# A change to a kernel

A Trainium2 kernel in raw Bass. Each change is traced through the code before it is run; then its result is given, and at the end why.

## The inputs

From the reference program:

~~~python
kernel_name = 'mk_macaron_d1_jaxref_r8_edc369'
_drawn_inputs = setup_inputs
def setup_inputs(seed: int=0):
    np.random.seed(seed)
    _w = jnp.asarray
    def _L0_attn_setup():
        import jax, jax.numpy as jnp
        import numpy as np
        D_MODEL = 128
        NUM_HEADS = 16
        B, S = (1, 512)
        key = jax.random.key(seed)
        kx, kq, kk, kv, ko = jax.random.split(key, 5)
        std = (1.0 / D_MODEL) ** 0.5
        def trunc(k):
            return std * jax.random.truncated_normal(k, -3.0, 3.0, (D_MODEL, D_MODEL), dtype=jnp.float32)
        return {'x': jax.random.normal(kx, (B, S, D_MODEL), dtype=jnp.float32), 'W_Q': trunc(kq), 'W_K': trunc(kk), 'W_V': trunc(kv), 'W_O': trunc(ko)}
    _L0_attn_in = _L0_attn_setup()
    def _L0_ffn_setup():
        import jax, jax.numpy as jnp
        import numpy as np
        NUM_EXPERTS = 8
        TOP_K = 2
        def _swiglu(x, w1, w2, w3):
            return jax.nn.silu(x @ w1) * (x @ w3) @ w2
        key = jax.random.key(seed)
        ks = jax.random.split(key, 9)
        B, S, D, H, E = (1, 128, 128, 128, NUM_EXPERTS)
        std = 0.02
        return {'x': jax.random.normal(ks[0], (B, S, D), jnp.float32), 'router_w': jax.random.normal(ks[1], (D, E), jnp.float32) * std, 'expert_bias': jnp.zeros((E,), jnp.float32), 'w1': jax.random.normal(ks[2], (E, D, H), jnp.float32) * std, 'w2': jax.random.normal(ks[3], (E, H, D), jnp.float32) * std, 'w3': jax.random.normal(ks[4], (E, D, H), jnp.float32) * std, 'sw1': jax.random.normal(ks[5], (D, H), jnp.float32) * std, 'sw2': jax.random.normal(ks[6], (H, D), jnp.float32) * std, 'sw3': jax.random.normal(ks[7], (D, H), jnp.float32) * std}
    _L0_ffn_in = _L0_ffn_setup()
    _d = {'L0_attn_x': _L0_attn_in['x'], 'L0_attn_W_Q': _L0_attn_in['W_Q'], 'L0_attn_W_K': _L0_attn_in['W_K'], 'L0_attn_W_V': _L0_attn_in['W_V'], 'L0_attn_W_O': _L0_attn_in['W_O'], 'L0_ffn_router_w': _L0_ffn_in['router_w'], 'L0_ffn_expert_bias': _L0_ffn_in['expert_bias'], 'L0_ffn_w1': _L0_ffn_in['w1'], 'L0_ffn_w2': _L0_ffn_in['w2'], 'L0_ffn_w3': _L0_ffn_in['w3'], 'L0_ffn_sw1': _L0_ffn_in['sw1'], 'L0_ffn_sw2': _L0_ffn_in['sw2'], 'L0_ffn_sw3': _L0_ffn_in['sw3']}
    _x0 = _d['L0_attn_x']
    _d['L0_attn_x'] = jax.random.normal(jax.random.fold_in(jax.random.key(seed), 1), (32, 256, 128), dtype=_x0.dtype)
    del _x0
    return _d
def setup_inputs(seed=0):
    import zlib
    import numpy as np
    out = dict(_drawn_inputs(seed))
    spreads = {'L0_ffn_expert_bias': (0.0, 0.8)}
    factors = {'L0_ffn_router_w': 8.0,
     'L0_ffn_w1': 8.0,
     'L0_ffn_w2': 8.0,
     'L0_ffn_w3': 8.0,
     'L0_ffn_sw1': 8.0,
     'L0_ffn_sw2': 8.0,
     'L0_ffn_sw3': 8.0}
    for name, (base, spread) in spreads.items():
        noise = np.random.default_rng([zlib.crc32(name.encode()), seed]).standard_normal(out[name].shape)
        drawn = base * np.exp(spread * noise) if base else spread * noise
        out[name] = jnp.asarray(drawn.astype(out[name].dtype))
    for name, factor in factors.items():
        out[name] = (out[name] * factor).astype(out[name].dtype)
    return out
~~~

## The kernel

This version passes the check below. Parts that the changes do not touch are left out, as marked.

~~~python
import math
from contextlib import ExitStack
import concourse.bass as bass
from concourse import mybir
ALU = mybir.AluOpType
ACT = mybir.ActivationFunctionType
AX = mybir.AxisListType
F32 = mybir.dt.float32
F16 = mybir.dt.float16
BF16 = mybir.dt.bfloat16
P = 128
SEQ = 256
TILES = 4
CHUNK = TILES * P
CHUNKS = 32 * SEQ // CHUNK
EXPERTS = 8
STEPS = EXPERTS + 1
LAG = 3
LN_EPS = 1e-5
HEADS = 16
HEAD = P // HEADS
GROUPS = 4
ROWS = P // GROUPS
MAX_ROW = 3 * HEAD
SCALE = float(HEAD) ** -0.5
UNITS = 4
FAR = 1e30
GATE_PARTS = (0, 2, 7, 12, 17, 20)
GATE_STEPS = GATE_PARTS[-1]
DMA = 16
def run_pairs(eng, chunk):
    chunk(0, 0)
    chunk(1, 1)
    with eng.Fori(1, CHUNKS // 2 - 1) as pair:
        chunk(pair * 2, 0)
        chunk(pair * 2 + 1, 1)
    chunk(CHUNKS - 2, 0)
    chunk(CHUNKS - 1, 1)
def is_first(c):
    return isinstance(c, int) and c == 0
def is_last(c):
    return isinstance(c, int) and c == CHUNKS - 1
def exists(c):
    return not isinstance(c, int) or 0 <= c < CHUNKS
def wait_count(eng, sem, value):
    if not isinstance(value, int) or value > 0:
        eng.wait_ge(sem, value)
LN_STEPS = 2 * TILES
def norm_stats(dve, nc, c, x, buf, step, scaled):
    base = c * LN_STEPS
    wait_count(dve, scaled, c)
    for t in range(TILES):
        nc.vector.bn_stats(buf["stats"][:, t, :], x[:, c * TILES + t, :]).then_inc(step, 1)
    dve.wait_ge(step, base + TILES)
    nc.vector.memset(buf["spare"][:, :], 0.0)
    for t in range(TILES):
        nc.vector.bn_aggr(buf["moments"][:, t, :], buf["stats"][:, t, :]).then_inc(step, 1)
def norm_root(pool, nc, c, buf, step, rooted):
    pool.wait_ge(step, (c + 1) * LN_STEPS)
    nc.gpsimd.tensor_tensor(buf["var_eps"][:, :], buf["moments"][:, :, 1], buf["eps"][:, :], ALU.add).then_inc(rooted, 1)
    pool.wait_ge(rooted, 2 * c + 1)
    nc.gpsimd.tensor_tensor(buf["rstd"][:, :], buf["var_eps"][:, :], buf["power"][:, :], ALU.pow).then_inc(rooted, 1)
def norm_scale(dve, nc, c, x, buf, rooted, scaled):
    dve.wait_ge(rooted, 2 * c + 2)
    for t in range(TILES):
        last = nc.vector.tensor_scalar(buf["xn"][:, t, :], x[:, c * TILES + t, :], buf["moments"][:, t, 0:1],
                                       buf["rstd"][:, t:t + 1], ALU.subtract, ALU.mult)
    last.then_inc(scaled, 1)
def ffn_phase(nc, x, consts, w, phase, x_dram, out):
    with ExitStack() as ctx:
        def sb(name, shape, dt):
            return ctx.enter_context(nc.sbuf_tensor(f"{name}_{phase}", shape, dt))
        def bank(name):
            return ctx.enter_context(nc.psum_tensor(f"{name}_{phase}", [P, CHUNK], F32))
        def sem(name):
            return ctx.enter_context(nc.semaphore(f"{name}_{phase}"))
# ... lines 77 to 91 left out
        yt = sb("yt", [P, CHUNK], F32)
        gate_t = [sb(f"gate_t{s}", [2 * EXPERTS, CHUNK], F16) for s in range(2)]
        g = {n: sb(n, [P, TILES, EXPERTS], F32) for n in
             ("shifted", "expd", "score", "biased", "hit", "rank", "first", "rest", "second", "gate")}
        top = {n: sb(n, [P, TILES], F32) for n in ("peak", "total", "inverse", "best1", "who1", "best2", "who2")}
        gate_parts = sb("gate_parts", [P, TILES, 2 * EXPERTS], F16)
        a_bank = [bank(f"a{s}") for s in range(2)]
        b_bank = [bank(f"b{s}") for s in range(2)]
        gate_bank, y_bank, t_bank, r_bank = bank("gate_b"), bank("y_b"), bank("t_b"), bank("r_b")
        logits = r_bank[:, 0:TILES * EXPERTS].rearrange("p (t e) -> p t e", e=EXPERTS)
        gate_tp = r_bank[0:2 * EXPERTS, 256:512].bitcast(F16)
        ln_rooted = sem("ln_rooted")
        x_loaded = [sem(f"x_loaded{s}") for s in range(2)]
        ln_step, ln_done, xt_done, xhi_done, xlo_done = (
            sem(n) for n in ("ln_step", "ln_done", "xt_done", "xhi_done", "xlo_done"))
        logits_done, gate_step, expd_done, gates_done, gate_tp_done, gate_t_done = (
            sem(n) for n in ("logits_done", "gate_step", "expd_done", "gates_done", "gate_tp_done", "gate_t_done"))
        a_done, b_done, silu_done, prod_done, gate_b_done, h_done = (
            sem(n) for n in ("a_done", "b_done", "silu_done", "prod_done", "gate_b_done", "h_done"))
# ... lines 111 to 114 left out
        def _(sp):
            if x_dram is not None:
                src = x_dram.rearrange("(c p) d -> p c d", p=P)
                for c in range(CHUNKS):
                    wait_count(sp, x_loaded[c % 2], c // 2 * DMA)
                    sp.dma_start(x[:, c * TILES:(c + 1) * TILES, :],
                                 src[:, c * TILES:(c + 1) * TILES, :]).then_inc(x_loaded[c % 2], DMA)
            if out is not None:
                dst = out.rearrange("(c p) d -> p c d", p=P)
                with sp.Fori(0, CHUNKS) as c:
                    sp.wait_ge(x_added, c + 1)
                    sp.dma_start(dst[:, bass.ds(c * TILES, TILES), :],
                                 x[:, bass.ds(c * TILES, TILES), :]).then_inc(stored, DMA)
                sp.wait_ge(stored, CHUNKS * DMA)
        @block.vector
        def _(dve):
            def norm(c, slot):
                if x_dram is not None:
                    dve.wait_ge(x_loaded[slot], ((c - slot) // 2 + 1) * DMA if isinstance(c, int)
                                else (c - slot) * (DMA // 2) + DMA)
                norm_stats(dve, nc, c, x, buf, ln_step, ln_done)
            def scale(c):
                wait_count(dve, xt_done, c)
                norm_scale(dve, nc, c, x, buf, ln_rooted, ln_done)
            def split_x(c, slot):
                dve.wait_ge(xhi_done, c + 1)
                nc.vector.tensor_tensor(xt_lo[slot][:, :], t_bank[:, :], xt_hi[slot][:, :],
                                        ALU.subtract).then_inc(xlo_done, 1)
            def gates(c, part):
                first, last = GATE_PARTS[part], GATE_PARTS[part + 1]
                if part > 0:
                    dve.wait_ge(gate_step, c * GATE_STEPS + first)
                done = [first]
                def then(ins):
                    done[0] += 1
                    ins.then_inc(gate_step, 1)
                    if done[0] < last:
                        dve.wait_ge(gate_step, c * GATE_STEPS + done[0])
                def wide(v):
                    return v[:, :].unsqueeze(2).to_broadcast([P, TILES, EXPERTS])
                bias = consts["bias"][:, :].unsqueeze(1).to_broadcast([P, TILES, EXPERTS])
                order = consts["order"][:, :].unsqueeze(1).to_broadcast([P, TILES, EXPERTS])
                if part == 0:
                    dve.wait_ge(logits_done, c + 1)
                    then(nc.vector.tensor_reduce(top["peak"][:, :], logits, AX.X, ALU.max))
                    then(nc.vector.tensor_tensor(g["shifted"][:, :, :], logits, wide(top["peak"]), ALU.subtract))
                if part == 1:
                    dve.wait_ge(expd_done, c + 1)
                    then(nc.vector.tensor_reduce(top["total"][:, :], g["expd"][:, :, :], AX.X, ALU.add))
                    then(nc.vector.reciprocal(top["inverse"][:, :], top["total"][:, :]))
                    then(nc.vector.tensor_tensor(g["score"][:, :, :], g["expd"][:, :, :], wide(top["inverse"]),
                                                 ALU.mult))
                    then(nc.vector.tensor_tensor(g["biased"][:, :, :], g["score"][:, :, :], bias, ALU.add))
                    then(nc.vector.tensor_reduce(top["best1"][:, :], g["biased"][:, :, :], AX.X, ALU.max))
                if part == 2:
                    then(nc.vector.tensor_tensor(g["hit"][:, :, :], g["biased"][:, :, :], wide(top["best1"]),
                                                 ALU.is_equal))
                    then(nc.vector.tensor_tensor(g["rank"][:, :, :], g["hit"][:, :, :], order, ALU.mult))
                    then(nc.vector.tensor_reduce(top["who1"][:, :], g["rank"][:, :, :], AX.X, ALU.max))
                    then(nc.vector.tensor_tensor(g["first"][:, :, :], g["rank"][:, :, :], wide(top["who1"]),
                                                 ALU.is_equal))
                    then(nc.vector.scalar_tensor_tensor(g["rest"][:, :, :], g["first"][:, :, :], -FAR,
                                                        g["biased"][:, :, :], ALU.mult, ALU.add))
                if part == 3:
                    then(nc.vector.tensor_reduce(top["best2"][:, :], g["rest"][:, :, :], AX.X, ALU.max))
                    then(nc.vector.tensor_tensor(g["hit"][:, :, :], g["rest"][:, :, :], wide(top["best2"]),
                                                 ALU.is_equal))
                    then(nc.vector.tensor_tensor(g["rank"][:, :, :], g["hit"][:, :, :], order, ALU.mult))
                    then(nc.vector.tensor_reduce(top["who2"][:, :], g["rank"][:, :, :], AX.X, ALU.max))
                    then(nc.vector.tensor_tensor(g["second"][:, :, :], g["rank"][:, :, :], wide(top["who2"]),
                                                 ALU.is_equal))
                if part == 4:
                    then(nc.vector.tensor_tensor(g["hit"][:, :, :], g["first"][:, :, :], g["second"][:, :, :],
                                                 ALU.add))
                    then(nc.vector.tensor_tensor(g["gate"][:, :, :], g["hit"][:, :, :], g["score"][:, :, :],
                                                 ALU.mult))
                    wait_count(dve, gate_tp_done, c)
                    then(nc.vector.tensor_copy(gate_parts[:, :, 0:EXPERTS], g["gate"][:, :, :]))
                    dve.wait_ge(gate_step, c * GATE_STEPS + done[0])
                    nc.vector.tensor_tensor(gate_parts[:, :, EXPERTS:2 * EXPERTS], g["gate"][:, :, :],
                                            gate_parts[:, :, 0:EXPERTS], ALU.subtract).then_inc(gates_done, 1)
                assert done[0] == last
            def swiglu(c, slot, e):
                n, k = c * STEPS + e, (slot + e) % 2
                dve.wait_ge(silu_done, n + 1)
                dve.wait_ge(b_done, n + 1)
                wait_count(dve, hhi_done, n - 2)
                wait_count(dve, hlo_done, n - 2)
                if e == 0:
                    nc.vector.tensor_tensor(h[e % 3][:, :], silu[k][:, :], b_bank[k][:, :], ALU.mult).then_inc(prod_done, 1)
                    return
                gated = c * EXPERTS + e - 1
                wait_count(dve, h_done, gated)
                nc.vector.tensor_tensor(prod[:, :], silu[k][:, :], b_bank[k][:, :], ALU.mult).then_inc(prod_done, 1)
                dve.wait_ge(prod_done, n + 1)
                dve.wait_ge(gate_b_done, gated + 1)
                nc.vector.tensor_tensor(h[e % 3][:, :], prod[:, :], gate_bank[:, :], ALU.mult).then_inc(h_done, 1)
            def residual(c):
                dve.wait_ge(y_tok_done, c + 1)
                nc.vector.tensor_tensor(x[:, bass.ds(c * TILES, TILES), :], x[:, bass.ds(c * TILES, TILES), :],
                                        t_bank[:, :].rearrange("p (t d) -> p t d", d=P), ALU.add).then_inc(x_added, 1)
            def chunk(c, slot):
                for e in range(STEPS):
                    swiglu(c, slot, e)
                    if e == 0 and not is_last(c):
                        split_x(c + 1, 1 - slot)
                    if e in (2, 3, 4, 5, 6) and not is_last(c):
                        gates(c + 1, e - 2)
                    if e == 4 and not is_first(c):
                        residual(c - 1)
                    if e == 6 and exists(c + 2):
                        norm(c + 2, slot)
                    if e == 7 and exists(c + 2):
                        scale(c + 2)
            norm(0, 0)
            scale(0)
            split_x(0, 0)
            norm(1, 1)
            scale(1)
            for part in range(len(GATE_PARTS) - 1):
                gates(0, part)
            run_pairs(dve, chunk)
            residual(CHUNKS - 1)
        @block.tensor
        def _(pe):
            def turn_x(c):
                pe.wait_ge(ln_done, c + 1)
                wait_count(pe, x_added, c - 2)
                for t in range(TILES):
                    last = nc.tensor.transpose(t_bank[:, t * P:(t + 1) * P], xn[:, t, :], ident[:, :])
                last.then_inc(xt_done, 1)
            def router(c, slot):
                pe.wait_ge(xhi_done, c + 1)
                pe.wait_ge(xlo_done, c + 1)
                wait_count(pe, gate_t_done, c)
                for t in range(TILES):
                    tile = slice(t * P, (t + 1) * P)
                    pairs = ((xt_hi, w["router_hi"]), (xt_hi, w["router_lo"]), (xt_lo, w["router_hi"]))
                    for i, (xs, ws) in enumerate(pairs):
                        last = nc.tensor.matmul(logits[:, t, :], xs[slot][:, tile], ws[:, :],
                                                start=(i == 0), stop=(i == 2))
                last.then_inc(logits_done, 1)
            def turn_gates(c):
                pe.wait_ge(gates_done, c + 1)
                for t in range(TILES):
                    last = nc.tensor.transpose(gate_tp[:, t * P:(t + 1) * P], gate_parts[:, t, :],
                                               consts["ident16"][:, :])
                last.then_inc(gate_tp_done, 1)
            def up(c, slot, e):
                n, k = c * STEPS + e, (slot + e) % 2
                if e == 0:
                    pe.wait_ge(xhi_done, c + 1)
                    pe.wait_ge(xlo_done, c + 1)
                for dst, name, free, done in ((a_bank, "w1", silu_done, a_done), (b_bank, "w3", prod_done, b_done)):
                    wait_count(pe, free, n - 1)
                    pairs = ((w[name + "_hi"], xt_hi), (w[name + "_lo"], xt_hi), (w[name + "_hi"], xt_lo))
                    for i, (ws, xs) in enumerate(pairs):
                        last = nc.tensor.matmul(dst[k][:, :], ws[:, e, :], xs[slot][:, :], start=(i == 0), stop=(i == 2))
                    last.then_inc(done, 1)
            def spread_gate(c, slot, e):
                if e == 1:
                    pe.wait_ge(gate_t_done, c + 1)
                wait_count(pe, h_done, c * EXPERTS + e - 1)
                nc.tensor.matmul(gate_bank[:, :], select_gate[:, e - 1, :], gate_t[slot][:, :],
                                 start=True, stop=True).then_inc(gate_b_done, 1)
            def down(c, slot, e):
                n, k = c * STEPS + e, e % 3
                pe.wait_ge(hhi_done, n + 1)
                pe.wait_ge(hlo_done, n + 1)
                if e == 0:
                    wait_count(pe, yt_done, c)
                pairs = ((w["w2_hi"], h_hi), (w["w2_lo"], h_hi), (w["w2_hi"], h_lo))
                for i, (ws, hs) in enumerate(pairs):
                    last = nc.tensor.matmul(y_bank[:, :], ws[:, e, :], hs[k][:, :],
                                            start=(e == 0 and i == 0), stop=(e == STEPS - 1 and i == 2))
                last.then_inc(w2_done, 1)
            def turn_y(c):
                pe.wait_ge(yt_done, c + 1)
                pe.wait_ge(xlo_done, min(c + 2, CHUNKS) if isinstance(c, int) else c + 2)
                for t in range(TILES):
                    last = nc.tensor.transpose(t_bank[:, t * P:(t + 1) * P], yt[:, t * P:(t + 1) * P], ident[:, :])
                last.then_inc(y_tok_done, 1)
            def chunk(c, slot):
                for e in range(STEPS):
                    up(c, slot, e)
                    if e > 0:
                        spread_gate(c, slot, e)
                    if e == 0 and not is_last(c):
                        turn_x(c + 1)
                    if e >= LAG:
                        down(c, slot, e - LAG)
                    elif not is_first(c):
                        down(c - 1, 1 - slot, STEPS - LAG + e)
                    if e == 1 and not is_last(c):
                        router(c + 1, 1 - slot)
                    if e == 3 and not is_first(c):
                        turn_y(c - 1)
                    if e == 7 and not is_last(c):
                        turn_gates(c + 1)
            turn_x(0)
            router(0, 0)
            turn_gates(0)
            run_pairs(pe, chunk)
            for e in range(STEPS - LAG, STEPS):
                down(CHUNKS - 1, 1, e)
            turn_y(CHUNKS - 1)
        @block.scalar
        def _(act):
            def split_x(c, slot):
                act.wait_ge(xt_done, c + 1)
                wait_count(act, b_done, (c - 1) * STEPS)
                nc.scalar.activation(xt_hi[slot][:, :], t_bank[:, :], ACT.Copy).then_inc(xhi_done, 1)
            def take_gates(c, slot):
                act.wait_ge(gate_tp_done, c + 1)
                wait_count(act, gate_b_done, (c - 1) * EXPERTS)
                nc.scalar.activation(gate_t[slot][:, :], gate_tp, ACT.Copy).then_inc(gate_t_done, 1)
            def silu_a(c, slot, e):
                n, k = c * STEPS + e, (slot + e) % 2
                act.wait_ge(a_done, n + 1)
                wait_count(act, prod_done, n - 1)
                nc.scalar.activation(silu[k][:, :], a_bank[k][:, :], ACT.Silu).then_inc(silu_done, 1)
            def split_h(c, slot, e):
                n, k = c * STEPS + e, e % 3
                if e == 0:
                    act.wait_ge(prod_done, n + 1)
                else:
                    act.wait_ge(h_done, c * EXPERTS + e)
                wait_count(act, w2_done, n - 2)
                wait_count(act, hlo_done, n - 2)
                nc.scalar.activation(h_hi[k][:, :], h[k][:, :], ACT.Copy).then_inc(hhi_done, 1)
            def take_y(c):
                act.wait_ge(w2_done, (c + 1) * STEPS)
                wait_count(act, y_tok_done, c)
                nc.scalar.activation(yt[:, :], y_bank[:, :], ACT.Copy, scale=0.5).then_inc(yt_done, 1)
            def chunk(c, slot):
                for e in range(STEPS):
                    silu_a(c, slot, e)
                    if e == 0 and not is_last(c):
                        split_x(c + 1, 1 - slot)
                    if e > 0:
                        split_h(c, slot, e - 1)
                    elif not is_first(c):
                        split_h(c - 1, 1 - slot, STEPS - 1)
                    if e == 3 and not is_first(c):
                        take_y(c - 1)
                    if e == 8 and not is_last(c):
                        take_gates(c + 1, 1 - slot)
            split_x(0, 0)
            take_gates(0, 0)
            run_pairs(act, chunk)
            split_h(CHUNKS - 1, 1, STEPS - 1)
            take_y(CHUNKS - 1)
        @block.gpsimd
        def _(pool):
            def expd(c):
                pool.wait_ge(gate_step, c * GATE_STEPS + GATE_PARTS[1])
                nc.gpsimd.tensor_tensor(g["expd"][:, :, :], consts["euler"][:, :, :], g["shifted"][:, :, :],
                                        ALU.pow).then_inc(expd_done, 1)
            def low_part(c, e):
                n, k = c * STEPS + e, e % 3
                pool.wait_ge(hhi_done, n + 1)
                wait_count(pool, w2_done, n - 2)
                nc.gpsimd.tensor_tensor(h_lo[k][:, :], h[k][:, :], h_hi[k][:, :], ALU.subtract).then_inc(hlo_done, 1)
            def chunk(c, slot):
                for e in range(STEPS):
                    low_part(c, e)
                    if e == 1 and not is_last(c):
                        expd(c + 1)
                    if e == 5 and exists(c + 2):
                        norm_root(pool, nc, c + 2, buf, ln_step, ln_rooted)
            norm_root(pool, nc, 0, buf, ln_step, ln_rooted)
            norm_root(pool, nc, 1, buf, ln_step, ln_rooted)
            expd(0)
            run_pairs(pool, chunk)
def split_weights(nc, consts, w, ffn, attn, bias, router):
    with ExitStack() as ctx:
        def sb(name, shape, dt):
            return ctx.enter_context(nc.sbuf_tensor(name, shape, dt))
        def sem(name):
            return ctx.enter_context(nc.semaphore(name))
        raw = {n: sb(f"raw_{n}", [P, STEPS, P], F32) for n in ("w1", "w3", "w2")}
        raw_router = sb("raw_router", [P, EXPERTS], F32)
        raw_attn = {n: sb(f"raw_{n}", [P, P], F32) for n in attn}
        turned_bank = ctx.enter_context(nc.psum_tensor("turned_bank", [P, 4 * P], F32))
        zeros = sb("zeros", [P, P], F32)
        loaded, zeroed, ident_done = sem("w_loaded"), sem("zeroed"), sem("ident_done")
        hi_done, lo_done, turned, tables = sem("w_hi_done"), sem("w_lo_done"), sem("w_turned"), sem("tables")
        loads = 6 + 2 + len(attn)
        names = ("w1", "w3", "w2")
        block = ctx.enter_context(nc.Block())
        @block.sync
        def _(sp):
            for n in names:
                shared, routed = ffn[n]
                sp.dma_start(raw[n][:, 0, :], shared).then_inc(loaded, DMA)
                sp.dma_start(raw[n][:, 1:STEPS, :], routed.rearrange("e d h -> d e h")).then_inc(loaded, DMA)
            sp.dma_start(raw_router[:, :], router).then_inc(loaded, DMA)
            sp.dma_start(consts["bias"][:, :], bias.rearrange("(a e) -> a e", a=1).to_broadcast([P, EXPERTS])
                         ).then_inc(loaded, DMA)
            for n in attn:
                sp.dma_start(raw_attn[n][:, :], attn[n]).then_inc(loaded, DMA)
            sp.wait_ge(loaded, loads * DMA)
        @block.gpsimd
        def _(pool):
            nc.gpsimd.memset(zeros[:, :], 0.0).then_inc(zeroed, 1)
            pool.wait_ge(zeroed, 1)
            nc.gpsimd.affine_select(out=consts["ident"][:, :], in_=zeros[:, :], compare_op=ALU.not_equal, fill=1.0,
                                    base=0, pattern=[[-1, P]], channel_multiplier=1).then_inc(ident_done, 1)
            nc.gpsimd.affine_select(out=consts["causal"][:, :], in_=zeros[:, :], compare_op=ALU.is_ge, fill=-FAR,
                                    base=0, pattern=[[-1, P]], channel_multiplier=1).then_inc(tables, 1)
            nc.gpsimd.memset(consts["eps"][:, :], LN_EPS).then_inc(tables, 1)
            nc.gpsimd.memset(consts["euler"][:, :, :], math.e).then_inc(tables, 1)
            nc.gpsimd.memset(consts["power"][:, :], -0.5).then_inc(tables, 1)
            for e in range(EXPERTS):
                nc.gpsimd.memset(consts["order"][:, e:e + 1], float(EXPERTS - e)).then_inc(tables, 1)
        @block.tensor
        def _(pe):
            pe.wait_ge(loaded, loads * DMA)
            pe.wait_ge(ident_done, 1)
            for i, n in enumerate(attn):
                last = nc.tensor.transpose(turned_bank[:, i * P:(i + 1) * P], raw_attn[n][:, :], consts["ident"][:, :])
            last.then_inc(turned, 1)
        @block.scalar
        def _(act):
            act.wait_ge(loaded, loads * DMA)
            for n in names:
                nc.scalar.activation(w[n + "_hi"][:, :, :], raw[n][:, :, :], ACT.Copy).then_inc(hi_done, 1)
            nc.scalar.activation(w["router_hi"][:, :], raw_router[:, :], ACT.Copy).then_inc(hi_done, 1)
            act.wait_ge(turned, 1)
            nc.scalar.activation(w["attn_hi"][:, :, :], turned_bank[:, :].rearrange("p (i n) -> p i n", n=P),
                                 ACT.Copy).then_inc(hi_done, 1)
        @block.vector
        def _(dve):
            dve.wait_ge(ident_done, 1)
            ident = consts["ident"]
            nc.vector.tensor_copy(consts["ident16"][:, :], ident[:, :]).then_inc(tables, 1)
            nc.vector.tensor_copy(consts["ident_b"][:, :], ident[:, :]).then_inc(tables, 1)
            K = 2 * EXPERTS
            nc.vector.tensor_tensor(consts["select_gate"][:, :, :],
                                    ident[0:K, 0:EXPERTS].unsqueeze(2).to_broadcast([K, EXPERTS, P]),
                                    ident[0:K, EXPERTS:K].unsqueeze(2).to_broadcast([K, EXPERTS, P]),
                                    ALU.add).then_inc(tables, 1)
            for i, n in enumerate(names):
                dve.wait_ge(hi_done, i + 1)
                nc.vector.tensor_tensor(w[n + "_lo"][:, :, :], raw[n][:, :, :], w[n + "_hi"][:, :, :],
                                        ALU.subtract).then_inc(lo_done, 1)
            dve.wait_ge(hi_done, 4)
            nc.vector.tensor_tensor(w["router_lo"][:, :], raw_router[:, :], w["router_hi"][:, :],
                                    ALU.subtract).then_inc(lo_done, 1)
            dve.wait_ge(hi_done, 5)
            nc.vector.tensor_tensor(w["attn_lo"][:, :, :], turned_bank[:, :].rearrange("p (i n) -> p i n", n=P),
                                    w["attn_hi"][:, :, :], ALU.subtract).then_inc(lo_done, 1)
            select_heads(nc, consts, tables)
def select_heads(nc, consts, tables):
    ident = consts["ident"][:, :].rearrange("p (g j d) -> p g j d", g=GROUPS, j=UNITS)
    for name, places in (("sel_q_hi", (0, 1)), ("sel_q_lo", (2,)), ("sel_k_hi", (0, 2)), ("sel_k_lo", (1,))):
        table = consts[name][:, :, :].rearrange("p g (j r) -> p g j r", r=ROWS)
        for place in range(ROWS // HEAD):
            dst = table[:, :, :, place * HEAD:(place + 1) * HEAD]
            if place in places:
                nc.vector.tensor_copy(dst, ident).then_inc(tables, 1)
            else:
                nc.vector.tensor_scalar(dst, ident, 0.0, None, ALU.mult).then_inc(tables, 1)
    nc.vector.tensor_reduce(consts["max_row"][:, :], consts["ident"][:, MAX_ROW:P:ROWS], AX.X,
                            ALU.add).then_inc(tables, 1)
JOBS = ["q", "k", "o10", "o11", "Q0", "K0", "y1", "Q1", "K1", "Q2", "K2", "z1", "Q3", "K3", "v", "m10", "m11",
        "o00", "o01", "y0", "z0", "x", "m00", "m01"]
SHIFT = {n: -2 if n == "x" else -1 if n in ("m00", "m01") or n[0] in "qkQKv" else 1 if n in ("o10", "o11", "y1", "z1")
         else 0 for n in JOBS}
def jobs_of(turn):
    return [n for n in JOBS if exists(turn - SHIFT[n])]
def job_at(c, name):
    if isinstance(c, int):
        turn = c + SHIFT[name]
        n = sum(len(jobs_of(t)) for t in range(-2, turn)) + jobs_of(turn).index(name)
        return n % 2, n // 2
    n = sum(len(jobs_of(t)) for t in range(-2, 1)) + (SHIFT[name] - 1) * len(JOBS) + JOBS.index(name)
    return n % 2, c * (len(JOBS) // 2) + n // 2
JOBS_BEHIND = ((("q", "k"), ("o10", "o11", "Q0", "K0"), ("y1", "Q1", "K1", "Q2", "K2"), ("z1", "Q3", "K3", "v")),
               ((), ("o00", "o01"), ("y0",), ("z0", "x")))
def attention_phase(nc, x, consts, w):
    with ExitStack() as ctx:
        def sb(name, shape, dt):
            return ctx.enter_context(nc.sbuf_tensor(f"{name}_at", shape, dt))
        def bank(name):
            return ctx.enter_context(nc.psum_tensor(f"{name}_at", [P, CHUNK], F32))
        def sem(name):
            return ctx.enter_context(nc.semaphore(f"{name}_at"))
# ... lines 503 to 534 left out
        def take(eng, c, name):
            k, before = job_at(c, name)
            eng.wait_ge(job_written[k], before + 1)
            return job_bank[k], job_taken[k]
        def wait_taken(eng, c, name):
            k, before = job_at(c, name)
            eng.wait_ge(job_taken[k], before + 1)
        def unit_rows(j):
            return slice(ROWS * j, ROWS * (j + 1))
        def turn_jobs(do, c, slot, names):
            for name in names:
                if exists(c - SHIFT[name]):
                    do(c - SHIFT[name], (slot - SHIFT[name]) % 2, name)
        @block.tensor
        def _(pe):
            def begin(c, name):
                k, before = job_at(c, name)
                wait_count(pe, job_taken[k], before)
                return job_bank[k], job_written[k]
            def product(dst, pairs):
                for n, (stationary, moving) in enumerate(pairs):
                    last = nc.tensor.matmul(dst, stationary, moving, start=(n == 0), stop=(n == 2))
                return last
# ... lines 558 to 615 left out
            def scores(c, slot, b, j):
                if j == 0 and b == 0:
                    wait_taken(pe, c, "Q3")
                    wait_taken(pe, c, "K3")
# ... lines 620 to 653 left out
            def weigh(c, slot, b, j):
                unit = c * 2 * UNITS + b * UNITS + j
                if j == 0 and b == 0:
                    wait_taken(pe, c, "v")
                pe.wait_ge(masked, unit * 2 + 2)
# ... lines 659 to 693 left out
        def _(dve):
            def norm(c):
                norm_stats(dve, nc, c, x, buf, ln_step, ln_done)
            def scale(c):
                if not is_first(c):
                    wait_taken(dve, c - 1, "x")
                norm_scale(dve, nc, c, x, buf, ln_rooted, ln_done)
# ... lines 701 to 736 left out
            def maxima(c, b, j):
                for i in range(3):
                    n = c * 24 + b * 12 + 3 * j + i
                    dve.wait_ge(scored, n + 1)
                    src = score_bank[(3 * j + i) % 2][:, :].rearrange("p (h k) -> p h k", k=P if i == 0 else SEQ)
                    dst = (neg_max[:, 0, :, j, MAX_ROW] if i == 0 else neg_max[:, 1, 2 * i - 2:2 * i, j, MAX_ROW])
                    nc.vector.tensor_reduce(dst, src, AX.X, ALU.max, negate=True).then_inc(max_done, 1)
            def turn(c, slot):
                for b in range(2):
                    for j in range(UNITS):
                        if b == 0:
                            maxima(c, 1, j)
                        elif exists(c + 1):
                            maxima(c + 1, 0, j)
                        if b == 1 and j == 1 and exists(c + 2):
                            norm(c + 2)
                        if b == 1 and j == 2 and exists(c + 2):
                            scale(c + 2)
                        turn_jobs(job, c, slot, JOBS_BEHIND[b][j])
# ... lines 756 to 775 left out
        @block.scalar
        def _(act):
            def job(c, slot, name):
                kind = name[0]
                if kind in "Qmoz":
                    return
                if kind == "y":
                    b = int(name[1])
                    if b == 1:
                        wait_taken(act, c, "z0")
                    elif not is_first(c):
                        wait_taken(act, c - 1, "z1")
                src, done = take(act, c, name)
                if kind == "x":
                    nc.scalar.activation(xt_hi[:, :], src[:, :], ACT.Copy).then_inc(xhi_done, 1)
                elif kind in "qk":
                    nc.scalar.activation(part[kind + "_hi"][:, :], src[:, :], ACT.Copy).then_inc(qkhi_done, 1)
                elif kind == "K":
                    nc.scalar.activation(k_pack[slot][:, int(name[1]), :], src[:, :], ACT.Identity,
                                         bias=consts["max_row"][:, :]).then_inc(done, 1)
                elif kind == "v":
                    nc.scalar.activation(v_ones[slot][:, :, :, 0:HEAD],
                                         src[:, :].rearrange("p (t h d) -> p t h d", t=TILES, d=HEAD),
                                         ACT.Copy).then_inc(done, 1)
                elif kind == "y":
                    nc.scalar.activation(yt_hi[:, :], src[:, 0:SEQ], ACT.Copy).then_inc(yhi_done, 1)
            def exponents(c, b, j):
                unit = c * 2 * UNITS + b * UNITS + j
                for i in range(3):
                    act.wait_ge(st_done, unit * 3 + i + 1)
                    if i == 0:
                        wait_count(act, pv_done, unit - 1)
                    nc.scalar.activation(probs[j % 2][:, i, :], prob_bank[i][:, :], ACT.Exp,
                                         scale=SCALE).then_inc(exp_done, 1)
            def take_o(c, b, j):
                unit = c * 2 * UNITS + b * UNITS + j
                act.wait_ge(pv_done, unit + 1)
                nc.scalar.activation(o_t[b][:, j, :], o_bank[:, 0:SEQ], ACT.Copy).then_inc(o_done, 1)
            def turn(c, slot):
                for b in range(2):
                    for j in range(UNITS):
                        exponents(c, b, j)
                        if j > 0:
                            take_o(c, b, j - 1)
                        elif b == 1:
                            take_o(c, 0, UNITS - 1)
                        elif exists(c - 1):
                            take_o(c - 1, 1, UNITS - 1)
                        turn_jobs(job, c, slot, JOBS_BEHIND[b][j])
            act.wait_ge(buffers_set, 1)
            turn_jobs(job, -2, 0, ("x",))
            turn_jobs(job, -1, 1, JOBS[:-3])
            turn_jobs(job, -1, 1, ("x",))
            run_pairs(act, turn)
            take_o(CHUNKS - 1, 1, UNITS - 1)
            turn_jobs(job, CHUNKS, 0, JOBS)
        @block.gpsimd
        def _(pool):
            def mask(c, b, j):
                unit = c * 2 * UNITS + b * UNITS + j
                for i in range(2):
                    pool.wait_ge(exp_done, unit * 3 + 2 + i)
                    pool.sem_inc(mask_begun, 1)
                    p = (probs[j % 2][:, 0:2, :].rearrange("p i (h q) -> p (i h) q", q=SEQ)[:, :, 0:P] if i == 0
                         else probs[j % 2][:, 2, :].rearrange("p (h q) -> p h q", q=P))
                    nc.gpsimd.affine_select(out=p, in_=p, compare_op=ALU.is_ge, fill=0.0, base=0,
                                            pattern=[[0, GROUPS], [1, P]], channel_multiplier=-1).then_inc(masked, 1)
            def turn(c, slot):
                for b in range(2):
                    for j in range(UNITS):
                        mask(c, b, j)
                        if b == 1 and j == 1 and exists(c + 2):
                            norm_root(pool, nc, c + 2, buf, ln_step, ln_rooted)
            norm_root(pool, nc, 0, buf, ln_step, ln_rooted)
            norm_root(pool, nc, 1, buf, ln_step, ln_rooted)
            run_pairs(pool, turn)
def macaron_kernel(nc, L0_attn_x, L0_attn_W_Q, L0_attn_W_K, L0_attn_W_V, L0_attn_W_O, L0_ffn_router_w,
                   L0_ffn_expert_bias, L0_ffn_w1, L0_ffn_w2, L0_ffn_w3, L0_ffn_sw1, L0_ffn_sw2, L0_ffn_sw3, out):
    with ExitStack() as ctx:
        def sb(name, shape, dt):
            return ctx.enter_context(nc.sbuf_tensor(name, shape, dt))
        x = sb("x", [P, CHUNKS * TILES, P], F32)
        consts = {
            "ident": sb("ident", [P, P], F32), "ident16": sb("ident16", [P, P], F16),
            "ident_b": sb("ident_b", [P, P], BF16), "causal": sb("causal", [P, P], BF16),
            "bias": sb("bias", [P, EXPERTS], F32), "order": sb("order", [P, EXPERTS], F32),
            "power": sb("power", [P, TILES], F32), "eps": sb("eps", [P, TILES], F32),
            "euler": sb("euler", [P, TILES, EXPERTS], F32),
            "max_row": sb("max_row", [P, 1], F32),
            "select_gate": sb("select_gate", [2 * EXPERTS, EXPERTS, P], F16),
        }
        for n in ("sel_q_hi", "sel_q_lo", "sel_k_hi", "sel_k_lo"):
            consts[n] = sb(n, [P, GROUPS, P], F16)
        w = {f"{n}_{part}": sb(f"{n}_{part}", [P, STEPS, P], F16)
             for n in ("w1", "w3", "w2") for part in ("hi", "lo")}
        for part in ("hi", "lo"):
            w["router_" + part] = sb("router_" + part, [P, EXPERTS], F16)
            w["attn_" + part] = sb("attn_" + part, [P, 4, P], F16)
        ffn = {"w1": (L0_ffn_sw1, L0_ffn_w1), "w3": (L0_ffn_sw3, L0_ffn_w3), "w2": (L0_ffn_sw2, L0_ffn_w2)}
        attn = {"wq": L0_attn_W_Q, "wk": L0_attn_W_K, "wv": L0_attn_W_V, "wo": L0_attn_W_O}
        x_dram = L0_attn_x.rearrange("b s d -> (b s) d")
        out_dram = out.rearrange("b s d -> (b s) d")
        split_weights(nc, consts, w, ffn, attn, L0_ffn_expert_bias, L0_ffn_router_w)
        ffn_phase(nc, x, consts, w, 0, x_dram, None)
        attention_phase(nc, x, consts, w)
        ffn_phase(nc, x, consts, w, 1, None, out_dram)
_INS = ['L0_attn_x', 'L0_attn_W_Q', 'L0_attn_W_K', 'L0_attn_W_V', 'L0_attn_W_O', 'L0_ffn_router_w',
        'L0_ffn_expert_bias', 'L0_ffn_w1', 'L0_ffn_w2', 'L0_ffn_w3', 'L0_ffn_sw1', 'L0_ffn_sw2', 'L0_ffn_sw3']
_OUTS = [((32, 256, 128), 'float32')]
def kernel(**inputs):
    import numpy as _np
    import concourse.bacc as _bacc
    from concourse import mybir as _mybir
    from concourse.bass_utils import run_bass_kernel_spmd as _run
    nc = _bacc.Bacc("TRN2", target_bir_lowering=False, num_devices=1)
    arrays, args = {}, []
    for name in _INS:
        a = _np.ascontiguousarray(inputs[name])
        arrays[f"in_{name}_dram"] = a
        args.append(nc.dram_tensor(f"in_{name}_dram", a.shape, _mybir.dt.from_np(a.dtype), kind="ExternalInput").ap())
    for i, (shape, dtype) in enumerate(_OUTS):
        dt = _mybir.dt.from_np(_np.dtype(dtype))
        args.append(nc.dram_tensor(f"out_{i}_dram", shape, dt, kind="ExternalOutput").ap())
    macaron_kernel(nc, *args)
    r = _run(nc, [arrays], core_ids=[0])
    got = tuple(r.results[0][f"out_{i}_dram"] for i in range(len(_OUTS)))
    return got[0]
~~~

## The check

Each version is built for the chip and then run in the instruction-level simulator with its race detector on. The run must end, and the outputs must be finite and agree with the reference within bounds. A version can fail by a data race, a semaphore race, a deadlock, NaN or inf, wrong values, a read of memory that it has not written, or a refusal by the build. The simulator fills memory that was never written with NaN and refuses most reads of bytes that still belong to an earlier tile. The race detector takes semaphore waits and drains, with what follows from them, as order. Queue order serves between TensorE's matmuls and transposes, except in the row-tile case below; on another engine it does not order a compute instruction's write after an earlier compute instruction's read, whatever the distance. It also counts as data races, when nothing orders them, two engines on one PSUM bank and 32-partition quadrant, reads included; two matmuls from different row tiles of one tiling mode into one bank and quadrant; and two Pool instructions in which different Q7 cores both read or both write the same 16 partitions, the cores being counted from each operand's start partition. A wait on an engine's compute instruction covers its earlier compute instructions. Most reads of SBUF or PSUM bytes last written under another tensor's name are refused, padding included.

## Change 1, to the kernel above

~~~diff
--- before.py
+++ after.py
@@ -1,4 +1,3 @@
-import math
 from contextlib import ExitStack
 import concourse.bass as bass
 from concourse import mybir
@@ -220,7 +219,7 @@
                         split_x(c + 1, 1 - slot)
                     if e in (2, 3, 4, 5, 6) and not is_last(c):
                         gates(c + 1, e - 2)
-                    if e == 4 and not is_first(c):
+                    if e == 5 and not is_first(c):
                         residual(c - 1)
                     if e == 6 and exists(c + 2):
                         norm(c + 2, slot)
@@ -307,7 +306,7 @@
                         down(c - 1, 1 - slot, STEPS - LAG + e)
                     if e == 1 and not is_last(c):
                         router(c + 1, 1 - slot)
-                    if e == 3 and not is_first(c):
+                    if e == 4 and not is_first(c):
                         turn_y(c - 1)
                     if e == 7 and not is_last(c):
                         turn_gates(c + 1)
@@ -324,6 +323,9 @@
                 act.wait_ge(xt_done, c + 1)
                 wait_count(act, b_done, (c - 1) * STEPS)
                 nc.scalar.activation(xt_hi[slot][:, :], t_bank[:, :], ACT.Copy).then_inc(xhi_done, 1)
+            def expd(c):
+                act.wait_ge(gate_step, c * GATE_STEPS + GATE_PARTS[1])
+                nc.scalar.activation(g["expd"][:, :, :], g["shifted"][:, :, :], ACT.Exp).then_inc(expd_done, 1)
             def take_gates(c, slot):
                 act.wait_ge(gate_tp_done, c + 1)
                 wait_count(act, gate_b_done, (c - 1) * EXPERTS)
@@ -355,21 +357,20 @@
                         split_h(c, slot, e - 1)
                     elif not is_first(c):
                         split_h(c - 1, 1 - slot, STEPS - 1)
-                    if e == 3 and not is_first(c):
+                    if e == 3 and not is_last(c):
+                        expd(c + 1)
+                    if e == 4 and not is_first(c):
                         take_y(c - 1)
                     if e == 8 and not is_last(c):
                         take_gates(c + 1, 1 - slot)
             split_x(0, 0)
+            expd(0)
             take_gates(0, 0)
             run_pairs(act, chunk)
             split_h(CHUNKS - 1, 1, STEPS - 1)
             take_y(CHUNKS - 1)
         @block.gpsimd
         def _(pool):
-            def expd(c):
-                pool.wait_ge(gate_step, c * GATE_STEPS + GATE_PARTS[1])
-                nc.gpsimd.tensor_tensor(g["expd"][:, :, :], consts["euler"][:, :, :], g["shifted"][:, :, :],
-                                        ALU.pow).then_inc(expd_done, 1)
             def low_part(c, e):
                 n, k = c * STEPS + e, e % 3
                 pool.wait_ge(hhi_done, n + 1)
@@ -378,13 +379,10 @@
             def chunk(c, slot):
                 for e in range(STEPS):
                     low_part(c, e)
-                    if e == 1 and not is_last(c):
-                        expd(c + 1)
                     if e == 5 and exists(c + 2):
                         norm_root(pool, nc, c + 2, buf, ln_step, ln_rooted)
             norm_root(pool, nc, 0, buf, ln_step, ln_rooted)
             norm_root(pool, nc, 1, buf, ln_step, ln_rooted)
-            expd(0)
             run_pairs(pool, chunk)
 def split_weights(nc, consts, w, ffn, attn, bias, router):
     with ExitStack() as ctx:
@@ -423,7 +421,6 @@
             nc.gpsimd.affine_select(out=consts["causal"][:, :], in_=zeros[:, :], compare_op=ALU.is_ge, fill=-FAR,
                                     base=0, pattern=[[-1, P]], channel_multiplier=1).then_inc(tables, 1)
             nc.gpsimd.memset(consts["eps"][:, :], LN_EPS).then_inc(tables, 1)
-            nc.gpsimd.memset(consts["euler"][:, :, :], math.e).then_inc(tables, 1)
             nc.gpsimd.memset(consts["power"][:, :], -0.5).then_inc(tables, 1)
             for e in range(EXPERTS):
                 nc.gpsimd.memset(consts["order"][:, e:e + 1], float(EXPERTS - e)).then_inc(tables, 1)
@@ -860,7 +857,6 @@
             "ident_b": sb("ident_b", [P, P], BF16), "causal": sb("causal", [P, P], BF16),
             "bias": sb("bias", [P, EXPERTS], F32), "order": sb("order", [P, EXPERTS], F32),
             "power": sb("power", [P, TILES], F32), "eps": sb("eps", [P, TILES], F32),
-            "euler": sb("euler", [P, TILES, EXPERTS], F32),
             "max_row": sb("max_row", [P, 1], F32),
             "select_gate": sb("select_gate", [2 * EXPERTS, EXPERTS, P], F16),
         }
~~~

### Trace

1. The hunks in order.
 - `import math` goes.
 - DVE `chunk`: `residual(c - 1)` moves from e == 4 to e == 5 (x, t_bank, y_tok_done, x_added).
 - PE `chunk`: `turn_y(c - 1)` moves from e == 3 to e == 4 (yt, t_bank, yt_done, xlo_done, y_tok_done).
 - ACT gains `expd`: an Exp from `g["shifted"]` to `g["expd"]`, waiting on gate_step and incrementing expd_done.
 - ACT `chunk`: `expd(c + 1)` is added at e == 3; `take_y(c - 1)` moves from e == 3 to e == 4 (y_bank, yt, w2_done, y_tok_done, yt_done). `expd(0)` goes between `split_x(0, 0)` and `take_gates(0, 0)`.
 - Pool loses `expd`, its calls and its wait on gate_step.
 - The `euler` memset (one increment of tables) and its SBUF tensor go.

2. Removed names. No printed line still uses `math` or `consts["euler"]`. The memset took one increment of `tables`; no printed line waits on `tables`, and lines 77 to 91, 111 to 114 and 503 to 534 are left out. The verdict does not rest on them. SBUF shrinks by 128 bytes per partition.

3. Is the new ACT instruction legal and ordered? Both operands are F32 in SBUF, [P, 4, 8], and Exp with no bias tile is an ACT function. It computes the same exp that e**shifted gave. The read of `shifted` follows `act.wait_ge(gate_step, c * GATE_STEPS + GATE_PARTS[1])`: 2 for c = 0, 22 for c = 1, 42 for c = 2. The second `then` of part 0 (the subtract) brings gate_step to that number, so the data is there. GATE_STEPS = 20 agrees with 2+5+5+5+3 calls of `then`.

4. Can `expd(c + 1)` overwrite `g["expd"]` while DVE still reads the values of chunk c? The DVE reads are in part 1 of c, whose increments come before 20(c+1)+2, and the ACT wait covers them. Can DVE overwrite `shifted` under the ACT read? Part 1 of c opens with `dve.wait_ge(expd_done, c + 1)`, ahead of part 0 of c + 1. Both directions are ordered.

5. Prologue. ACT: `split_x(0, 0)` needs xt_done 1 from `turn_x(0)`, which needs ln_done 1. `expd(0)` needs gate_step 2, which DVE reaches after `norm(1, 1)`, `scale(1)` and `gates(0, 0)`. `scale(1)` needs ln_rooted 4 from Pool, whose two `norm_root` calls no longer have `expd(0)` behind them. `router(0, 0)` supplies logits_done 1. DVE part 1 needs expd_done 1, from ACT. Part 4 gives gates_done 1, PE `turn_gates(0)` follows, then `take_gates(0, 0)`. The prologue ends.

6. Chunk 0 around the new `expd(1)`. ACT at e = 3 runs `silu_a(0, 0, 3)`, `split_h(0, 0, 2)`, then waits for gate_step 22. DVE gives that in `gates(1, 0)` at e = 2, after `router(1, 1)` from PE at e = 1. DVE at e = 3 runs `swiglu(0, 0, 3)`, which needs silu_done 4, issued before `expd(1)` on ACT; then `gates(1, 1)` waits for expd_done 2. No circle. `take_y` and `turn_y` do not run, since `is_first(0)`.

7. Chunk 1, where `take_y(0)` first runs. Question: who needs yt_done, and is it needed before the new place can supply it? PE at e = 3 runs `up(1, 1, 3)`, `spread_gate(1, 1, 3)`, then, since e >= LAG, `down(1, 1, 0)`. Its e argument is 0, so it meets `if e == 0: wait_count(pe, yt_done, c)`, with c = 1: wait for yt_done >= 1. In chunk 0 the value was 0 and no wait was emitted.

8. Who raises yt_done to 1? Only `take_y`: its activation with `.then_inc(yt_done, 1)`. The first call is `take_y(0)` in ACT chunk 1, now under `if e == 4`. In program order ACT first passes `silu_a(1, 1, 4)`, the first line of that trip. There n = 9 + 4 = 13, and `act.wait_ge(a_done, n + 1)` asks for 14.

9. Who raises a_done to 14? `up` gives one per call: nine in chunk 0, then `up(1, 1, 0)` to `up(1, 1, 3)` make 13. The fourteenth is `up(1, 1, 4)`, the first call of PE trip e = 4, behind `down(1, 1, 0)` of trip 3. PE is stopped on the wait of yt_done there. So PE waits for `take_y(0)`, and `take_y(0)` stands behind a wait for PE's next trip. A closed circle.

10. Could anything break it? A wait blocks the engine's own later instructions. The only reorder the Trainium skill's TensorE page gives is pulling LDWEIGHTS ahead of in-flight matmuls; matmuls stay in program order, so a_done 14 cannot come early. The older place was open: at e = 3 `silu_a` asks for 13, which `up(1, 1, 3)` gives before the `down`; `take_y(0)` needs w2_done 9, from `down(0, 0, 8)` at PE trip 2.

11. Do the engines reach that point? PE's `down(1, 1, 0)` needs hhi_done 10 and hlo_done 10. `split_h(1, 1, 0)` runs at ACT e = 1; Pool's `low_part(1, 0)` needs w2_done >= 7, given by `down(0, 0, 6)` at PE e = 0. ACT at e = 3 passes `split_h(1, 1, 2)` (w2_done 9, hlo_done 9) and `expd(2)` (gate_step 42, from DVE e = 2). Then DVE stops in `swiglu(1, 1, 4)` for silu_done 14, and Pool in `low_part(1, 3)` for hhi_done 13. All compute engines stand still.

12. The other moves. `residual(0)` at DVE e = 5 follows `turn_y(0)` at PE e = 4 through y_tok_done, and `turn_x(c + 1)` asks for x_added >= c - 1, which an earlier chunk supplied. `turn_y` keeps its xlo_done wait before it writes t_bank. These moves agree with each other and add no unordered access, but the first never executes.

13. Weighing. No race, illegal operand or unwritten read appears in the printed lines before chunk 1. The circle PE (yt_done >= 1) to ACT (a_done >= 14) to PE depends on no timing and occurs in the first FFN phase, at trips 3 and 4 of chunk 1. The forecast is a deadlock on every schedule.

Verdict before the run: it deadlocks (chance of passing: 2 in 100).

### Result

The version deadlocked.

~~~text
DeadlockException: Deadlock detected!
simulate(): machine quiescent with 25 timeline(s) still parked — deadlock:
  core 0 I-1563: parked on SemWait { wait: SyncWait { sync_type: semaphore, id: 130, ant_name: Some("yt_done_0"), wait_mode: sem_ge_imm, wait_value: Some(1), wait_reg: None }, receive_overhead_ns: 29 }
  core 0 I-2519: parked on SemWait { wait: SyncWait { sync_type: semaphore, id: 121, ant_name: Some("a_done_0"), wait_mode: sem_ge_imm, wait_value: Some(14), wait_reg: None }, receive_overhead_ns: 4 }
  core 0 I-3016: parked on SemWait { wait: SyncWait { sync_type: semaphore, id: 127, ant_name: Some("hhi_done_0"), wait_mode: sem_ge_imm, wait_value: Some(13), wait_reg: None }, receive_overhead_ns: 8 }
  core 0 I-3242: parked on SemWait { wait: SyncWait { sync_type: semaphore, id: 97, ant_name: Some("barrier_Pool_Activation_PE_DVE_SP_release"), wait_mode: sem_ge_imm, wait_value: Some(1), wait_reg: None }, receive_overhead_ns: 0 }
[cut]
~~~

## Trying a fix

Steps 7 to 9 found it. The message's `yt_done_0` >= 1 is PE's `down(1, 1, 0)`; `a_done_0` >= 14 is ACT's `silu_a(1, 1, 4)`, standing before `take_y(0)`. `take_y` has to run within ACT trip 3, before that wait.

~~~diff
--- before.py
+++ after.py
@@ -360,5 +360,5 @@
                     if e == 3 and not is_last(c):
                         expd(c + 1)
-                    if e == 4 and not is_first(c):
+                    if e == 3 and not is_first(c):
                         take_y(c - 1)
                     if e == 8 and not is_last(c):
~~~

At trip 3 ACT has passed a_done 13, and w2_done 9 comes from PE trip 2, so `take_y(0)` can release `down(1, 1, 0)`. The new risk is `expd(c + 1)` standing before `take_y(c - 1)`: its gate_step comes from DVE trip 2, which needs nothing of PE trip 3. `turn_y` and `residual` stay at 4 and 5, ordered by y_tok_done and x_added. What remains is the Exp values near a top-two tie; that risk looks small. Chance of passing: 93 in 100.

The patched version passed the check.

The run confirms that, with `take_y(c - 1)` at e == 3, both FFN phases end without a race and with values inside the bounds; the patched version was not run on a chip. The patch cures the fault and adds no wait. It gives up only the move of `take_y`; Exp on ACT and the later `turn_y` and `residual` stay. Calling `take_y(c - 1)` ahead of `silu_a` in trip 4 would give ACT the same order of instructions as the patch, since `take_y` is the last call of trip 3.

## Why change 1 failed

The deciding rule is program order: an engine blocked on a wait issues nothing that stands behind it. Before the change, `take_y` stood in the same trip as the `down` that needs it, behind a `silu_a` whose `up` PE issues ahead of that `down`. A chip would hang as well (not run): the Trainium skill's page on debugging hangs names an unsatisfiable set of semaphore waits as a cause, and the TensorE page keeps matmuls in program order.

The trace in hindsight. Steps 7 to 9 decided it, and their counts hold when recounted. The message confirms step 11's Pool wait too; the fourth wait it shows is on a barrier semaphore. The DVE wait for silu_done in step 11 is not in the visible part of the message but follows from the code. The patched version keeps the Exp on ACT, `residual` at e == 5 and `turn_y` at e == 4, which supports steps 3, 4 and 12 in the simulator. Step 2 left the unprinted lines open; the patched version, also without `euler`, settles that doubt for the check.

To carry over. When a call that raises a semaphore moves to a later trip of an engine's loop, find the consumer's trip, lag included, and check that no wait now ahead of the call depends on work behind that consumer.
